# A change to a kernel

A Trainium2 kernel in Tile. Each change is traced through the code before it is run; then its result is given, and at the end why.

## The inputs

From the reference program:

~~~python
kernel_name = 'mk_adj_resnorm_d4_adj_128_d8a973'
~~~

The reference program's inputs, by name, type and shape:

~~~text
x: float32 [16, 1024, 128]
adj: float32 [16, 1024, 1024]
nodemask: int32 [16, 1024]
L0_gnn_W_w: float32 [128, 128]
L0_gnn_W_b: float32 [128]
L0_gnn_A: float32 [128, 128]
L0_gnn_gate_w: float32 [1, 256]
L0_gnn_gate_b: float32 [1]
L1_gnn_Wr1: float32 [128, 128]
L1_gnn_Wx1: float32 [128, 128]
L1_gnn_b1: float32 [128]
L1_gnn_g1: float32 [128]
L1_gnn_be1: float32 [128]
L1_gnn_Wr2: float32 [128, 128]
L1_gnn_Wx2: float32 [128, 128]
L1_gnn_b2: float32 [128]
L1_gnn_g2: float32 [128]
L1_gnn_be2: float32 [128]
L1_gnn_Wr3: float32 [128, 128]
L1_gnn_Wx3: float32 [128, 128]
L1_gnn_b3: float32 [128]
L1_gnn_g3: float32 [128]
L1_gnn_be3: float32 [128]
L1_gnn_Wl: float32 [384, 128]
L1_gnn_bl: float32 [128]
L2_gnn_W_w: float32 [128, 128]
L2_gnn_W_b: float32 [128]
L2_gnn_A: float32 [128, 128]
L2_gnn_ig_w: float32 [1, 256]
L2_gnn_ig_b: float32 [1]
L2_gnn_fg_w: float32 [1, 256]
L2_gnn_fg_b: float32 [1]
L2_gnn_og_w: float32 [1, 256]
L2_gnn_og_b: float32 [1]
L3_gnn_W0: float32 [128, 128]
L3_gnn_b0: float32 [128]
L3_gnn_W1: float32 [128, 128]
L3_gnn_b1: float32 [128]
L3_gnn_W2: float32 [128, 128]
L3_gnn_b2: float32 [128]
~~~

## The kernel

This version passes the check below. Parts that the changes do not touch are left out, as marked.

~~~python
from contextlib import ExitStack
from itertools import islice
import concourse.bass as bass
import concourse.tile as tile
from concourse import mybir
from concourse._compat import with_exitstack
from concourse.masks import make_identity
F32 = mybir.dt.float32
F16 = mybir.dt.float16
F32R = mybir.dt.float32r
BF16 = mybir.dt.bfloat16
I32 = mybir.dt.int32
# ... lines 13 to 15 left out
OP = mybir.AluOpType
AX = mybir.AxisListType
PSUM = bass.MemoryType.PSUM
DRAM = bass.MemoryType.DRAM
P = 128
# ... lines 21 to 28 left out
def general_kernel(ctx: ExitStack, tc: tile.TileContext, t: dict, out: bass.AP):
    nc = tc.nc
    B, N, D = t["x"].shape
    NT = N // P
    H2 = N // 512
    BT = B * NT
    consts = ctx.enter_context(tc.tile_pool(name="g_consts", bufs=1))
    dram = ctx.enter_context(tc.tile_pool(name="g_dram", bufs=1, space=DRAM))
    identf = consts.tile([P, P], F32, name="identf")
    make_identity(nc, identf)
    identb = consts.tile([P, P], BF16, name="identb")
    nc.vector.tensor_copy(identb, identf)
    onesf = consts.tile([P, P], F32, name="onesf")
    nc.vector.memset(onesf, 1.0)
    mhalf = consts.tile([P, NT], F32, name="mhalf")
    nc.vector.memset(mhalf, -0.5)
    half = consts.tile([P, 1], F32, name="half")
# ... lines 46 to 52 left out
    mf = consts.tile([P, BT], F32, name="mf")
    mok = consts.tile([P, BT], F32, name="mok")
    moff = consts.tile([P, BT], F32, name="moff")
    deg = consts.tile([P, BT], F32, name="deg")
    dinv = consts.tile([P, BT], F32, name="dinv")
    bn_ab = [consts.tile([P, 2], F32, name=f"bn_ab{l}") for l in range(3)]
    def nat(ap):
        return ap.rearrange("(t p) d -> p t d", p=P)
    def row_bcast(pool, src, n, name):
        v = pool.tile([P, n], F32, name=name)
        nc.sync.dma_start(v, bass.AP(tensor=src.tensor, offset=src.offset, ap=[[0, P], [1, n]]))
        return v
    def column(pool, src, name):
        v = pool.tile([P, 1], F32, name=name)
        nc.sync.dma_start(v, bass.AP(tensor=src.tensor, offset=src.offset, ap=[[1, P], [1, 1]]))
        return v
    def matrix(pool, src, name):
        v = pool.tile([P, P], F32, name=name)
        nc.sync.dma_start(v, src)
        return v
    def transposed(pool, psum, src, name):
        v = pool.tile([P, P], F32, name=name)
        p = psum.tile([P, P], F32, name="wtr", tag="tr")
        nc.tensor.transpose(p, src, identf)
        nc.vector.tensor_copy(v, p)
        return v
    def transpose_tiles(psum, src, tag="w"):
        p = psum.tile([P, N], F32, name="ptr", tag=tag)
        for i in range(NT):
            s = src[:, i, :] if len(src.shape) == 3 else src[:, i * P:(i + 1) * P]
# ... lines 83 to 90 left out
    def tiles3(ap):
        return ap.rearrange("p (t d) -> p t d", d=P)
    def per_row(v):
        return v[:, :, None].to_broadcast([P, NT, P])
    def per_col(v):
        return v[:, None, :].to_broadcast([P, NT, P])
# ... lines 97 to 118 left out
    def attention_tile(work, small, psum, acc, jt, hT, G, hn, aT, masked_sum):
# ... lines 120 to 126 left out
        else:
            nc.vector.tensor_scalar(msk, aT, 0.0, None, op0=OP.is_gt)
            nc.vector.tensor_tensor(em, e, msk, op=OP.mult)
            nc.vector.tensor_reduce(mx, em, AX.X, OP.max)
# ... lines 131 to 142 left out
    def attention_operands(work, psum, xT, WT, bcol, As):
        hT = work.tile([P, N], F32, name="hT")
        nc.scalar.activation(hT, wide_matmul(psum, WT, xT), AF.Identity, bias=bcol)
# ... lines 146 to 148 left out
        nc.scalar.copy(G, wide_matmul(psum, As, hT))
# ... lines 150 to 156 left out
    with tc.tile_pool(name="m_sb", bufs=1) as sb, tc.tile_pool(name="m_ps", bufs=1, space=PSUM) as ps:
# ... lines 158 to 169 left out
    with ExitStack() as ph:
        wts = ph.enter_context(tc.tile_pool(name="l0_w", bufs=1))
        work = ph.enter_context(tc.tile_pool(name="l0_work", bufs=1))
        small = ph.enter_context(tc.tile_pool(name="l0_small", bufs=3))
        ps_t = ph.enter_context(tc.tile_pool(name="l0_pt", bufs=2, space=PSUM))
        ps_w = ph.enter_context(tc.tile_pool(name="l0_pw", bufs=2, space=PSUM))
        ps_a = ph.enter_context(tc.tile_pool(name="l0_pa", bufs=1, space=PSUM))
        W0T = transposed(wts, ps_t, matrix(wts, t["L0_gnn_W_w"], "l0W"), "l0WT")
        b0 = column(wts, t["L0_gnn_W_b"], "l0b")
        As0 = symmetric(wts, ps_t, matrix(wts, t["L0_gnn_A"], "l0A"), "l0As")
        gw = wts.tile([P, 2], F32, name="l0gw")
        with nc.allow_non_contiguous_dma(reason="a vector of 256"):
            nc.sync.dma_start(gw, t["L0_gnn_gate_w"].rearrange("o (h d) -> d (o h)", d=P))
        gb = row_bcast(wts, t["L0_gnn_gate_b"], 1, "l0gb")
        gbh = wts.tile([P, 1], F32, name="l0gbh")
        nc.vector.tensor_scalar(gbh, gb, 0.5, None, op0=OP.mult)
        for b in range(B):
            xn = work.tile([P, NT, P], F32, name="xn", bufs=2)
            nc.sync.dma_start(xn, nat(t["x"][b]))
            xT = work.tile([P, N], F32, name="xT")
            nc.scalar.copy(xT, transpose_tiles(ps_w, xn))
            hT, hn, G = attention_operands(work, ps_w, xT, W0T, b0, As0)
            acc = ps_a.tile([P, N], F32, name="acc")
            degp = small.tile([P, NT, NT], F32, name="degp", bufs=2)
            for jt in range(NT):
# ... lines 195 to 198 left out
                for h in range(H2):
# ... lines 200 to 202 left out
                    nc.scalar.copy(aT[:, h * 512:(h + 1) * 512], p)
                nc.scalar.dma_start(adjT_d[b][js, :], aT)
                nc.vector.tensor_scalar(C[b][:, :, js], an, 0.0, None, op0=OP.is_gt)
                nc.vector.tensor_reduce(degp[:, jt, :], an, AX.X, OP.add)
                attention_tile(work, small, ps_w, acc, jt, hT, G, hn, aT, True)
            nc.vector.tensor_reduce(deg[:, b * NT:(b + 1) * NT], degp.rearrange("p j i -> p i j"), AX.X, OP.add)
            hpT = work.tile([P, N], F32, name="hpT")
            nc.scalar.activation(hpT, acc, AF.Relu)
            pz = ps_t.tile([P, NT], F32, name="pz", tag="tr")
            for i in range(NT):
                c = slice(i * P, (i + 1) * P)
                nc.tensor.matmul(pz[:, i:i + 1], xT[:, c], gw[:, 0:1], start=True, stop=False)
                nc.tensor.matmul(pz[:, i:i + 1], hpT[:, c], gw[:, 1:2], start=False, stop=True)
            co = small.tile([P, NT], F32, name="co")
            nc.scalar.activation(co, pz, AF.Tanh, scale=0.5, bias=gbh)
            nc.vector.tensor_scalar(co, co, 0.5, 0.5, op0=OP.mult, op1=OP.add)
            php = tiles3(transpose_tiles(ps_w, hpT))
            r = work.tile([P, NT, P], F32, name="r")
            nc.vector.tensor_sub(r, xn, php)
            nc.vector.tensor_mul(r, r, per_row(co))
            nc.vector.tensor_add(xn, xn, php)
            nc.gpsimd.tensor_tensor(r, r, xn, op=OP.add)
            layernorm(small, r)
            nc.gpsimd.dma_start(nat(x1_d[b]), r)
    with tc.tile_pool(name="d_sb", bufs=1) as sb, tc.tile_pool(name="d_ps", bufs=1, space=PSUM) as ps:
# ... lines 228 to 234 left out
        nc.gpsimd.tensor_tensor(dg, dg, mhalf[:, 0:1].to_broadcast([P, BT]), op=OP.pow)
# ... lines 236 to 244 left out
        small = ph.enter_context(tc.tile_pool(name="dl_small", bufs=2))
# ... lines 246 to 357 left out
    for l, s in enumerate(H_STEPS):
        with ExitStack() as ph:
            wts = ph.enter_context(tc.tile_pool(name=f"l1{s}_w", bufs=1))
            work = ph.enter_context(tc.tile_pool(name=f"l1{s}_work", bufs=2))
            small = ph.enter_context(tc.tile_pool(name=f"l1{s}_small", bufs=2))
            ps_w = ph.enter_context(tc.tile_pool(name=f"l1{s}_pw", bufs=2, space=PSUM))
# ... lines 364 to 366 left out
            bB = row_bcast(wts, t[f"L1_gnn_b{s}"], P, "bB")
            gcol = column(wts, t[f"L1_gnn_g{s}"], "gcol")
            becol = column(wts, t[f"L1_gnn_be{s}"], "becol")
            stats = wts.tile([P, B * H2, 6], F32, name="stats")
            for b in range(B):
                hn = work.tile([P, NT, P], F32, name="hn")
                hT = work.tile([P, N], F32, name="hT")
                if l == 0:
                    nc.sync.dma_start(hn, nat(x1_d[b]))
                    nc.scalar.copy(hT, transpose_tiles(ps_w, hn))
                else:
# ... lines 378 to 380 left out
                    nc.scalar.copy(hn.rearrange("p t d -> p (t d)"), transpose_tiles(ps_w, hT))
                rdeg = work.tile([P, N], F32, name="rdeg")
                if l:
                    nc.sync.dma_start(rdeg, bass.AP(tensor=rdeg_d[b].tensor, offset=rdeg_d[b].offset,
# ... lines 385 to 436 left out
    with ExitStack() as ph:
        wts = ph.enter_context(tc.tile_pool(name="l2_w", bufs=1))
        work = ph.enter_context(tc.tile_pool(name="l2_work", bufs=1))
        small = ph.enter_context(tc.tile_pool(name="l2_small", bufs=3))
        ps_w = ph.enter_context(tc.tile_pool(name="l2_pw", bufs=2, space=PSUM))
        ps_a = ph.enter_context(tc.tile_pool(name="l2_pa", bufs=1, space=PSUM))
        ps_t = ph.enter_context(tc.tile_pool(name="l2_pt", bufs=2, space=PSUM))
        Wl = wts.tile([P, 3, P], F32, name="Wl")
        nc.sync.dma_start(Wl, nat(t["L1_gnn_Wl"]))
        blB = row_bcast(wts, t["L1_gnn_bl"], P, "blB")
        W2T = transposed(wts, ps_t, matrix(wts, t["L2_gnn_W_w"], "l2W"), "l2WT")
        b2 = column(wts, t["L2_gnn_W_b"], "l2b")
        As2 = symmetric(wts, ps_t, matrix(wts, t["L2_gnn_A"], "l2A"), "l2As")
        gw = wts.tile([P, 2, 3], F32, name="l2gw")
        gb = wts.tile([P, 3], F32, name="l2gb")
        for i, n in enumerate(("ig", "fg", "og")):
            with nc.allow_non_contiguous_dma(reason="a vector of 256"):
                nc.sync.dma_start(gw[:, :, i], t[f"L2_gnn_{n}_w"].rearrange("o (h d) -> d (o h)", d=P))
            src = t[f"L2_gnn_{n}_b"]
            nc.sync.dma_start(gb[:, i:i + 1], bass.AP(tensor=src.tensor, offset=src.offset, ap=[[0, P], [1, 1]]))
# ... lines 457 to 459 left out
        c0 = column(wts, t["L3_gnn_b0"], "c0")
        c1 = column(wts, t["L3_gnn_b1"], "c1")
        c2 = column(wts, t["L3_gnn_b2"], "c2")
        def elu(src, bcol, name):
            lo = work.tile([P, N], F32, name="elo", tag="elo")
            hi = work.tile([P, N], F32, name=name, tag="ehi", bufs=2)
            if bcol is None:
                nc.vector.tensor_scalar(lo, src, 0.0, None, op0=OP.min)
                nc.scalar.activation(hi, src, AF.Relu)
            else:
                nc.vector.tensor_scalar(lo, src, bcol, 0.0, op0=OP.add, op1=OP.min)
                nc.scalar.activation(hi, src, AF.Relu, bias=bcol)
# ... lines 472 to 474 left out
        def propagate(zT, U, aT, db, dB):
            pz = ps_w.tile([P, NT, P], F32, name="pz", tag="w")
            for i in range(NT):
                nc.tensor.matmul(pz[:, i, :], zT[:, i * P:(i + 1) * P], U, start=True, stop=True)
            zn = work.tile([P, NT, P], F32, name="zn")
            nc.vector.tensor_mul(zn, pz, per_row(db))
# ... lines 481 to 488 left out
        for b in range(B):
            bs = slice(b * NT, (b + 1) * NT)
            hb = []
            for l in range(3):
# ... lines 493 to 495 left out
                hb.append(h)
            xn = work.tile([P, NT, P], F32, name="xn", bufs=2)
            nc.sync.dma_start(xn, nat(x1_d[b]))
            py = ps_w.tile([P, NT, P], F32, name="py", tag="w")
# ... lines 500 to 508 left out
            nc.gpsimd.tensor_tensor(xn, xn, yn, op=OP.add)
            layernorm(small, xn)
            xT = work.tile([P, N], F32, name="xT")
            nc.scalar.copy(xT, transpose_tiles(ps_w, xn))
            hT, hn, G = attention_operands(work, ps_w, xT, W2T, b2, As2)
            acc = ps_a.tile([P, N], F32, name="acc", tag="acc")
            aT = []
            for jt in range(NT):
# ... lines 517 to 520 left out
                aT.append(a)
            hpT = work.tile([P, N], F32, name="hpT")
            nc.scalar.activation(hpT, acc, AF.Relu)
            pg = ps_t.tile([P, NT, 3], F32, name="pg", tag="tr")
            for i in range(NT):
                c = slice(i * P, (i + 1) * P)
                nc.tensor.matmul(pg[:, i, :], xT[:, c], gw[:, 0, :], start=True, stop=False)
                nc.tensor.matmul(pg[:, i, :], hpT[:, c], gw[:, 1, :], start=False, stop=True)
            gt = small.tile([P, NT, 3], F32, name="gt")
            nc.vector.tensor_add(gt, pg, gb[:, None, :].to_broadcast([P, NT, 3]))
            nc.scalar.activation(gt, gt, AF.Tanh, scale=0.5)
            nc.vector.tensor_scalar(gt, gt, 0.5, 0.5, op0=OP.mult, op1=OP.add)
            php = tiles3(transpose_tiles(ps_w, hpT))
            yn = work.tile([P, NT, P], F32, name="yn")
            f = work.tile([P, NT, P], F32, name="f")
            nc.vector.tensor_mul(yn, php, per_row(gt[:, :, 0]))
            nc.vector.tensor_mul(f, xn, per_row(gt[:, :, 1]))
# ... lines 538 to 540 left out
            nc.vector.tensor_mul(yn, yn, per_row(gt[:, :, 2]))
            nc.gpsimd.tensor_tensor(xn, xn, yn, op=OP.add)
            layernorm(small, xn)
            xT = work.tile([P, N], F32, name="xT")
            nc.scalar.copy(xT, transpose_tiles(ps_w, xn))
            dB = work.tile([P, N], F32, name="dB")
            nc.sync.dma_start(dB, bass.AP(tensor=dinv_d.tensor, offset=dinv_d.offset + b * N, ap=[[0, P], [1, N]]))
            h = elu(wide_matmul(ps_w, U0, xT), c0, "h0")
# ... lines 549 to 552 left out
            nc.vector.tensor_add(xn, xn, tiles3(transpose_tiles(ps_w, r)))
            layernorm(small, xn)
            nc.gpsimd.dma_start(nat(out[b]), xn)
@with_exitstack
def fast_kernel(ctx: ExitStack, tc: tile.TileContext, t: dict, out: bass.AP, flag: bass.AP):
    nc = tc.nc
    B, N, D = t["x"].shape
    NT = N // P
    H2 = N // 512
    BT = B * NT
    consts = ctx.enter_context(tc.tile_pool(name="consts", bufs=1))
    dram = ctx.enter_context(tc.tile_pool(name="dram", bufs=1, space=DRAM))
    identf = consts.tile([P, P], F32, name="identf")
    make_identity(nc, identf)
    identb = consts.tile([P, P], BF16, name="identb")
    nc.vector.tensor_copy(identb, identf)
    onesf = consts.tile([P, 1], F32, name="onesf")
    nc.vector.memset(onesf, 1.0)
    mhalf = consts.tile([P, NT], F32, name="mhalf")
    nc.vector.memset(mhalf, -0.5)
    half = consts.tile([P, 1], F32, name="half")
    nc.vector.memset(half, 0.5)
    adj8_d = [dram.tile([P, NT, N // 4], F32, name=f"adj8_d{b}") for b in range(B)]
    dil8_d = [dram.tile([P, NT, N // 4], F32, name=f"dil8_d{b}") for b in range(B)]
    ag_d = [dram.tile([D, N], F32, name=f"ag_d{b}") for b in range(B)]
    x1_d = [dram.tile([N, D], F32, name=f"x1_d{b}") for b in range(B)]
    hT_d = [[dram.tile([D, N], F32, name=f"h{l}T_d{b}") for b in range(B)] for l in range(3)]
    rdeg_d = [dram.tile([NT, P], F32, name=f"rdeg_d{b}") for b in range(B)]
    dinv_d = dram.tile([BT, P], F32, name="dinv_d")
    mf = consts.tile([P, BT], F32, name="mf")
# ... lines 583 to 589 stand in the diff
    zeros = mx0
    nodeg = consts.tile([P, B], F32, name="nodeg")
    nc.vector.memset(nodeg, 1.0)
    nomem = consts.tile([P, 1], F32, name="nomem")
    bn_ab = [consts.tile([P, 2], F32, name=f"bn_ab{l}") for l in range(3)]
    def nat(ap):
        return ap.rearrange("(t p) d -> p t d", p=P)
    def row_bcast(pool, src, n, name):
        v = pool.tile([P, n], F32, name=name)
        nc.sync.dma_start(v, bass.AP(tensor=src.tensor, offset=src.offset, ap=[[0, P], [1, n]]))
        return v
    def column(pool, src, name):
        v = pool.tile([P, 1], F32, name=name)
        nc.sync.dma_start(v, bass.AP(tensor=src.tensor, offset=src.offset, ap=[[1, P], [1, 1]]))
        return v
    def matrix(pool, src, name):
        v = pool.tile([P, P], F32, name=name)
        nc.sync.dma_start(v, src)
        return v
    def transposed(pool, psum, src, name, tag="tr"):
        v = pool.tile([P, P], F32, name=name)
        p = psum.tile([P, P], F32, name="wtr", tag=tag)
        nc.tensor.transpose(p, src, identf)
        nc.vector.tensor_copy(v, p)
        return v
    def transpose_tiles(psum, src, tag="w"):
        p = psum.tile([P, N], F32, name="ptr", tag=tag)
        for i in range(NT):
            s = src[:, i, :] if len(src.shape) == 3 else src[:, i * P:(i + 1) * P]
# ... lines 619 to 625 left out
        return p
    def tiles3(ap):
        return ap.rearrange("p (t d) -> p t d", d=P)
    def per_row(v):
        return v[:, :, None].to_broadcast([P, NT, P])
    def per_col(v):
        return v[:, None, :].to_broadcast([P, NT, P])
    def power_mhalf(pool, v, floor=None, add=None, name="rst"):
        n = v.shape[1]
        r = pool.tile([P, n], F32, name=name)
        if add is not None:
            nc.vector.tensor_scalar(r, v, add, None, op0=OP.add)
        else:
            nc.vector.tensor_scalar(r, v, floor, None, op0=OP.max)
        nc.gpsimd.tensor_tensor(r, r, mhalf[:, :n], op=OP.pow)
        return r
    def halves(psum, tag="h"):
        for h in range(H2):
            p = psum.tile([P, 512], F32, name="ph", tag=tag)
            yield p, slice(h * 512, (h + 1) * 512), range(h * 4, h * 4 + 4)
    def turned(psum, src, tag="h"):
        for p, c, blocks in halves(psum, tag):
            for i, k in enumerate(blocks):
                s = src[:, k, :] if len(src.shape) == 3 else src[:, k * P:(k + 1) * P]
                nc.tensor.transpose(p[:, i * P:(i + 1) * P], s, identf)
            yield p, c, slice(blocks[0], blocks[-1] + 1)
    def products(psum, *pairs):
        for p, c, _ in halves(psum):
# ... lines 654 to 659 stand in the diff
        st = small.tile([P, NT, 6], F32, name="ln_st")
        mv = small.tile([P, NT, 2], F32, name="ln_mv")
        for i in range(NT):
            nc.vector.bn_stats(st[:, i, :], r[:, i, :])
        for i in range(NT):
            nc.vector.bn_aggr(mv[:, i, :], st[:, i, :])
        rstd = power_mhalf(small, mv[:, :, 1], add=LN_EPS, name="ln_rstd")
        nb = small.tile([P, NT], F32, name="ln_nb")
        nc.vector.scalar_tensor_tensor(nb, mv[:, :, 0], -1.0, rstd, op0=OP.mult, op1=OP.mult)
        for i in range(NT):
            nc.scalar.activation(r[:, i, :], r[:, i, :], AF.Identity, scale=rstd[:, i:i + 1], bias=nb[:, i:i + 1])
    class Batch:
        pass
    def take_turns(streams):
        while streams:
            streams = [s for s in streams if next(s, streams) is not streams]
    def in_turn(before, attention, after, ahead=1, state=None):
        state = state or [Batch() for _ in range(B)]
        take_turns([before(state[b], b) for b in range(ahead)])
        for b in range(B - 1):
            streams = [attention(state[b], b)]
            if b:
                streams.append(after(state[b - 1], b - 1))
            if b + 1 >= ahead:
                streams.append(before(state[b + 1], b + 1))
            take_turns(streams)
        last, beside = attention(state[B - 1], B - 1), after(state[B - 2], B - 2)
        for i, _ in enumerate(last):
# ... lines 688 to 696 left out
    with tc.tile_pool(name="m_sb", bufs=1) as sb, tc.tile_pool(name="m_ps", bufs=1, space=PSUM) as ps:
# ... lines 698 to 705 left out
    upper = consts.tile([P, P], BF16, name="upper")
# ... lines 707 to 709 left out
    upper8 = consts.tile([P, P], FP8, name="upper8")
    nc.vector.tensor_copy(upper8, upper, saturate=False)
    step = consts.tile([P, P + 512], BF16, name="step")
    nc.vector.memset(step, 2.0)
    nc.vector.scalar_tensor_tensor(step[:, :P], upper, 2.0, identb, op0=OP.mult, op1=OP.add)
    step0 = consts.tile([P, P], BF16, name="step0")
    nc.vector.tensor_copy(step0, step[:, :P])
    nc.vector.memset(step0[:, 0:1], 2.0)
    onec = consts.tile([P, 1], BF16, name="onec")
    nc.vector.memset(onec, 1.0)
    twos = step[:, P:]
    negone = consts.tile([P, 1], F32, name="negone")
    nc.vector.memset(negone, -1.0)
    off = consts.tile([P, NT, B], F32, name="off")
    nc.vector.tensor_scalar(off, mok.rearrange("p (b k) -> p k b", k=NT), -1.0, 1.0e5, op0=OP.add, op1=OP.mult)
    carry_ctx, carry2_ctx = ExitStack(), ExitStack()
    Yq = []
    for ctx_, side in ((carry_ctx, "left"), (carry2_ctx, "right")):
        pool = ctx_.enter_context(tc.tile_pool(name=f"carry_{side}", bufs=1, side=side))
        Yq += [pool.tile([P, QB, NT, N], FP8, name=f"carry{len(Yq) + i}") for i in range(B // QB // 2)]
    Y = [Yq[b // QB][:, b % QB] for b in range(B)]
    with ExitStack() as ph:
        wts = ph.enter_context(tc.tile_pool(name="l0_w", bufs=1))
        ps_w = ph.enter_context(tc.tile_pool(name="l0_pw", bufs=2, space=PSUM))
        ps_a = ph.enter_context(tc.tile_pool(name="l0_pa", bufs=1, space=PSUM))
        ps_h = ph.enter_context(tc.tile_pool(name="l0_ph", bufs=2, space=PSUM))
        with tc.tile_pool(name="l0_raw", bufs=1) as raw:
            W0T = transposed(wts, ps_h, matrix(raw, t["L0_gnn_W_w"], "l0W"), "l0WT", "h")
            As0 = symmetric(wts, ps_h, matrix(raw, t["L0_gnn_A"], "l0A"), "l0As", "h")
# ... lines 739 to 747 stand in the diff
        nbig = wts.tile([P, 1], F32, name="l0nbig")
        nc.vector.memset(nbig, -BIG)
        def before(s, b):
            s.xn = work.tile([P, NT, P], F32, name="xn", bufs=3)
            nc.sync.dma_start(s.xn, nat(t["x"][b]))
            for it in range(NT):
                c = b * NT + it
                an = work.tile([P, N], F32, name="an", bufs=2)
                nc.sync.dma_start(an, t["adj"][b][it * P:(it + 1) * P, :])
                ab = work.tile([P, N], BF16, name="ab", bufs=2)
                nc.scalar.activation(ab, an, AF.Copy, accum_out=deg[:, c:c + 1])
                chk = work.tile([P, N], FP8, name="chk")
                nc.vector.scalar_tensor_tensor(chk, an, 0.0, an, op0=OP.is_gt, op1=OP.not_equal,
                                               accum_out=other[:, c:c + 1], saturate=False)
                pt = ps_h.tile([P, NT, P], BF16, name="pt", tag="h")
                for jt in range(NT):
                    nc.tensor.transpose(pt[:, jt, :], ab[:, jt * P:(jt + 1) * P], identb)
                nc.vector.tensor_scalar(Y[b][:, :, it * P:(it + 1) * P], pt, 0.0, None, op0=OP.is_gt, saturate=False)
                if it == 1:
                    xT = work.tile([P, N], F32, name="xT")
                    for p, c, _ in turned(ps_h, s.xn):
                        nc.scalar.copy(xT[:, c], p)
                elif it == 3:
# ... lines 771 to 785 stand in the diff
                        nc.vector.tensor_copy(s.hn[:, c], p)
                yield
            nc.gpsimd.dma_start(adj8_d[b], Y[b].bitcast(F32))
        def attention(s, b):
            s.acc = ps_a.tile([P, N], F32, name="acc")
            for jt in range(NT):
                js = slice(jt * P, (jt + 1) * P)
                c = b * NT + jt
                mx = mx0[:, c:c + 1]
                msk = work.tile([P, N], BF16, name="msk", bufs=2)
                nc.scalar.activation(msk, Y[b][:, jt, :], AF.Identity, scale=BIG, bias=nbig)
                e = wide_matmul(ps_w, s.hT[:, js], s.G)
                em = work.tile([P, N], F32, name="em", bufs=2)
                nc.vector.tensor_tensor_reduce(em, e, msk, 1.0, -3.0e38, op0=OP.add, op1=OP.max, accum_out=mx)
                nmx = small.tile([P, 1], F32, name="nmx")
                nc.vector.tensor_scalar(nmx, mx, -1.0, None, op0=OP.mult)
                sm = small.tile([P, 1], F32, name="sm")
                nc.scalar.activation(em, em, AF.Exp, bias=nmx, accum_out=sm)
                rs = small.tile([P, 1], F32, name="rs")
                nc.vector.reciprocal(rs, sm)
                hs = small.tile([P, P], F32, name="hs")
                nc.vector.tensor_scalar(hs, s.hn[:, js], rs, None, op0=OP.mult)
                for h in range(H2):
                    c = slice(h * 512, (h + 1) * 512)
                    nc.tensor.matmul(s.acc[:, c], hs, em[:, c], start=(jt == 0), stop=(jt == NT - 1))
                yield
        def after(s, b):
            hpT = work.tile([P, N], F32, name="hpT")
# ... lines 814 to 820 stand in the diff
            cx = small.tile([P, NT], F32, name="cx")
            nc.vector.tensor_scalar(cx, co, 0.5, 1.5, op0=OP.mult, op1=OP.add)
            nc.vector.tensor_scalar(co, co, -0.5, 0.5, op0=OP.mult, op1=OP.add)
            yield
            r = work.tile([P, NT, P], F32, name="r")
            nc.vector.tensor_mul(s.xn, s.xn, per_row(cx))
            for p, c, k in turned(ps_h, hpT):
                nc.vector.tensor_mul(r[:, k, :], tiles3(p), half_rows(co[:, k]))
            nc.vector.tensor_add(s.xn, s.xn, r)
            yield
            normed(small, s.xn)
            nc.gpsimd.dma_start(nat(x1_d[b]), s.xn)
            yield
        in_turn(before, attention, after)
    with ExitStack() as ph:
        sb = ph.enter_context(tc.tile_pool(name="dl_sb", bufs=2))
        small = ph.enter_context(tc.tile_pool(name="dl_small", bufs=3))
        ps_s = ph.enter_context(tc.tile_pool(name="dl_ps", bufs=3, space=PSUM))
        ps_c = ph.enter_context(tc.tile_pool(name="dl_pc", bufs=2, space=PSUM))
        ps_b = ph.enter_context(tc.tile_pool(name="dl_pb", bufs=2, space=PSUM))
        ps_d = ph.enter_context(tc.tile_pool(name="dl_pd", bufs=1, space=PSUM))
        nc.vector.tensor_scalar(mx0, mx0, -1.0e15, None, op0=OP.is_lt)
        nc.vector.tensor_reduce(nomem, mx0, AX.X, OP.max)
        nc.vector.tensor_scalar(deg, deg, 1.0, 1.0, op0=OP.add, op1=OP.max)
        nc.gpsimd.tensor_tensor(dinv, deg, mhalf[:, 0:1].to_broadcast([P, BT]), op=OP.pow)
        pt = ps_s.tile([BT, P], F32, name="pt", tag="s")
        nc.tensor.transpose(pt, dinv, identf)
        dt = sb.tile([BT, P], F32, name="dt", bufs=1)
        nc.vector.tensor_copy(dt, pt)
# ... lines 850 to 852 left out
        def per_member(v):
            return v[:, :, None].to_broadcast([P, v.shape[1], P])
        def prepare(st, k, g):
# ... lines 856 to 863 left out
            for q in range(GB // QB):
# ... lines 865 to 869 left out
                nc.vector.tensor_tensor(words(uY), words(Yg[:, :, k, ks]),
                                        words(upper8)[:, None, :].to_broadcast([P, QB, P // 4]), op=OP.bitwise_and)
# ... lines 872 to 900 left out
        def fixed_point(st, k, g):
# ... lines 902 to 925 left out
            nc.vector.tensor_tensor(bad[:, 0, k, gs], ti, prev, op=OP.not_equal)
# ... lines 927 to 944 left out
            nc.vector.tensor_tensor(bad[:, 1, k, gs], en, mk, op=OP.not_equal)
# ... lines 946 to 975 left out
            start = prepare(*then) if then else None
            for i in range(GB):
                removal(*now, i)
                yield
                if then and i % QB == QB - 1:
                    next(start)
                    yield
        G2 = B // GB
        steps = [(Batch(), k, g) for k in range(NT) for g in range(G2)]
        for s in steps[:G2]:
            for _ in prepare(*s):
                pass
        for i in range(len(steps) + 1):
            streams = [fixed_point(*steps[i])] if i < len(steps) else []
            if i:
                streams.append(removals(steps[i - 1], steps[i - 1 + G2] if i - 1 + G2 < len(steps) else None))
            take_turns(streams)
    class Layers23:
        def __init__(self):
            self.ctx = ExitStack()
            self.wts = self.ctx.enter_context(tc.tile_pool(name="l2_w", bufs=1, side="right", reuse_waits="tile"))
            self.ins = self.ctx.enter_context(tc.tile_pool(name="l2_in", bufs=1, side="right", reuse_waits="tile"))
            self.state = [Batch() for _ in range(B)]
        def weights(self, ps_h):
            wts = self.wts
            self.Wl = wts.tile([P, 3, P], F32, name="Wl")
            nc.sync.dma_start(self.Wl, nat(t["L1_gnn_Wl"]))
            self.blcol = column(wts, t["L1_gnn_bl"], "blcol")
# ... lines 1004 to 1015 stand in the diff
            self.nbig = wts.tile([P, 1], F32, name="nbig")
            nc.vector.memset(self.nbig, -BIG)
        def take_norms(self, psum):
            pc = psum.tile([P, 1], F32, name="pc", tag="h")
            for l in range(3):
                nc.tensor.matmul(pc, self.Wl[:, l, :], bn_ab[l][:, 1:2], start=(l == 0), stop=(l == 2))
            nc.vector.tensor_add(self.blcol, self.blcol, pc)
            for l in range(3):
                nc.vector.tensor_scalar(self.Wl[:, l, :], self.Wl[:, l, :], bn_ab[l][:, 0:1], None, op0=OP.mult)
        def load(self, s, b):
            s.A8 = self.ins.tile([P, NT, N], FP8, name="A8", bufs=3)
            nc.sync.dma_start(s.A8.bitcast(F32), adj8_d[b])
            s.hb = []
            for l in range(3):
                h = self.ins.tile([P, N], F32, name=f"hb{l}")
                nc.sync.dma_start(h, hT_d[l][b])
                s.hb.append(h)
            s.xn = self.ins.tile([P, NT, P], F32, name="xn", bufs=3)
            nc.sync.dma_start(s.xn, nat(x1_d[b]))
    with ExitStack() as ph:
        wts = ph.enter_context(tc.tile_pool(name="l1_w", bufs=1))
        work = ph.enter_context(tc.tile_pool(name="l1_work", bufs=2))
        carry2_ctx.close()
        wide_ctx = ExitStack()
        wide_pool = wide_ctx.enter_context(tc.tile_pool(name="l1_wide", bufs=1, side="right", reuse_waits="tile"))
        small = ph.enter_context(tc.tile_pool(name="l1_small", bufs=2))
        ps_h = ph.enter_context(tc.tile_pool(name="l1_ph", bufs=4, space=PSUM))
        ps_a = ph.enter_context(tc.tile_pool(name="l1_pa", bufs=4, space=PSUM))
        def split(n):
            hi = work.tile([P, NT, P], F32R, name="hi")
            lo = work.tile([P, NT, P], F32R, name="lo", bufs=1)
            nc.scalar.copy(hi, n)
# ... lines 1048 to 1056 left out
        def widened(A):
            for h in range(H2):
                c = slice(h * 512, (h + 1) * 512)
                for i in range(NT // 2):
# ... lines 1061 to 1063 left out
                    else:
                        nc.scalar.copy(a, A[:, 2 * i:2 * i + 2, c])
# ... lines 1066 to 1076 left out
        class Step:
            def __init__(self, l, before):
# ... lines 1079 to 1082 left out
                self.bcol = column(wts, t[f"L1_gnn_b{s}"], f"b{s}")
                self.gcol = column(wts, t[f"L1_gnn_g{s}"], f"gcol{s}")
                self.becol = column(wts, t[f"L1_gnn_be{s}"], f"becol{s}")
# ... lines 1086 to 1090 left out
            def take_norm(self):
# ... lines 1092 to 1094 left out
                pc = ps_h.tile([P, 1], F32, name="pc", tag="h")
# ... lines 1096 to 1126 left out
            def load_rdeg(self, b):
                st = self.batches[b]
                st.rdeg = work.tile([P, N], F32, name="rdeg", bufs=3)
                nc.sync.dma_start(st.rdeg, bass.AP(tensor=rdeg_d[b].tensor, offset=rdeg_d[b].offset,
                                                   ap=[[0, P], [1, N]]))
            def first(self, b):
                st = self.batches[b]
                row = work.tile([1, N], F16, name="row", bufs=1)
                for acc, c in degree_product(st.A):
                    nc.scalar.copy(row[:, c], acc[0:1, :])
                d16 = small.tile([NT, P], F16, name="d16", bufs=1)
                nc.gpsimd.dma_start(d16, row)
                nc.vector.tensor_reduce(nodeg[:NT, b:b + 1], d16, AX.X, OP.min)
# ... lines 1140 to 1146 left out
                for p, c, _ in turned(ps_h, st.x):
                    nc.scalar.copy(st.hT[:, c], p)
# ... lines 1149 to 1156 left out
            def out(self, b):
                st = self.batches[b]
                oT = work.tile([P, N], F32, name="oT")
                for p, c in products(ps_h, (self.Wx, st.hT), (self.Wr, st.ag)):
# ... lines 1161 to 1164 left out
                for p, c, k in turned(*((ps_a, oT, "acc") if self.l == 2 else (ps_h, oT))):
                    nc.scalar.activation(oT[:, c], p, AF.Square)
                    nc.vector.tensor_reduce(ss[:, k], tiles3(oT[:, c]), AX.X, OP.add)
                    turns.append((p, k))
# ... lines 1169 to 1172 left out
                for p, k in turns:
                    nc.vector.scalar_tensor_tensor(st.n[:, k, :], tiles3(p), 0.0, half_rows(rn[:, k]),
                                                   op0=OP.max, op1=OP.mult)
                yield
            def keep(self, b):
                st = self.batches[b]
                nT = work.tile([P, N], F32, name="nT", tag="hi" if self.l == 2 else "oT")
                for p, c, k in turned(ps_h, st.n):
                    nc.scalar.copy(nT[:, c], p)
# ... lines 1182 to 1194 left out
        before = None
        left = []
        lag = 0, 0, 1
        for l in range(3):
# ... lines 1199 to 1207 left out
            for i in range(B + lag[l]):
                streams, left = left, []
                if i + 1 + lead < B:
                    streams.append(step.load(i + 1 + lead))
                if l == 0 and i + 1 < B:
                    streams.append(step.first(i + 1))
                if i < B:
                    streams.append(outs[i] if l < 2 else islice(outs[i], 1))
                if l == 2 and i:
                    streams.append(outs[i - 1])
                if i > lag[l]:
                    streams.append(step.keep(i - 1 - lag[l]))
                take_turns(streams)
                if l == 2 and i == 0:
                    wide_ctx.close()
                    l2 = Layers23()
                elif l == 2 and i == B - 4:
                    l2.weights(ps_h)
                elif l == 2 and i == B - 3:
                    l2.load(l2.state[0], 0)
# ... lines 1228 to 1234 left out
    with ExitStack() as ph:
        work = ph.enter_context(tc.tile_pool(name="l2_work", bufs=1, reuse_waits="tile"))
        small = ph.enter_context(tc.tile_pool(name="l2_small", bufs=3, reuse_waits="tile"))
        ps_w = ph.enter_context(tc.tile_pool(name="l2_pw", bufs=2, space=PSUM, reuse_waits="tile"))
        ps_a = ph.enter_context(tc.tile_pool(name="l2_pa", bufs=1, space=PSUM, reuse_waits="tile"))
        ps_h = ph.enter_context(tc.tile_pool(name="l2_ph", bufs=2, space=PSUM, reuse_waits="tile"))
        W2T, b2, As2, gw, gb, nbig, blcol, Wl = l2.W2T, l2.b2, l2.As2, l2.gw, l2.gb, l2.nbig, l2.blcol, l2.Wl
        (U0, U1, U2), (c0, c1, c2) = l2.U, l2.c
        l2.take_norms(ps_h)
        def wide(name, bufs=1, dtype=F32):
            return work.tile([P, N], dtype, name=name, bufs=bufs)
        def rows(name, bufs=1, dtype=F32):
            return work.tile([P, NT, P], dtype, name=name, bufs=bufs)
        def elu(hi, src, bcol):
            lo = work.tile([P, src.shape[1]], F32, name="elo", bufs=2)
            if bcol is None:
                nc.scalar.activation(lo, src, AF.Exp)
                nc.vector.tensor_scalar(lo, lo, 1.0, -1.0, op0=OP.min, op1=OP.add)
                nc.vector.tensor_tensor(hi, src, lo, op=OP.max)
            else:
                nc.scalar.activation(lo, src, AF.Exp, bias=bcol)
                nc.vector.tensor_scalar(lo, lo, 1.0, -1.0, op0=OP.min, op1=OP.add)
                nc.vector.scalar_tensor_tensor(hi, src, bcol, lo, op0=OP.add, op1=OP.max)
        def scaled_parts(zT, U, db):
            zn = rows("zn")
            hi, lo = rows("zhi", 2, F32R), rows("zlo", 2, F32R)
            for p, c, blocks in halves(ps_h):
                k = slice(blocks[0], blocks[-1] + 1)
                for i, j in enumerate(blocks):
                    nc.tensor.matmul(p[:, i * P:(i + 1) * P], zT[:, j * P:(j + 1) * P], U, start=True, stop=True)
                z = zn[:, k, :]
                nc.vector.tensor_mul(z, tiles3(p), half_rows(db[:, k]))
                nc.scalar.copy(hi[:, k, :], z)
                nc.vector.tensor_sub(lo[:, k, :], z, hi[:, k, :].bitcast(F32))
            return hi, lo
        def propagated(parts, A, dB):
            r = wide("prop")
            for p, c, _ in halves(ps_h):
                for i, part in enumerate(parts):
                    for jt in range(NT):
                        nc.tensor.matmul(p, part[:, jt, :], A[:, jt, c], start=(jt == 0 and i == 0),
                                         stop=(jt == NT - 1 and i == 1))
                nc.vector.tensor_mul(r[:, c], p, dB[:, c])
            return r
        def before(s, b):
            if b:
                l2.load(s, b)
            yield
            yT = wide("yT")
            for p, c in products(ps_h, *((Wl[:, l, :], s.hb[l]) for l in range(3))):
                nc.scalar.activation(yT[:, c], p, AF.Identity, bias=blcol)
            yn = rows("yn", 2)
            for p, c, k in turned(ps_h, yT):
                nc.vector.tensor_mul(yn[:, k, :], tiles3(p), half_rows(mf[:, b * NT + k.start:b * NT + k.stop]))
            nc.vector.tensor_add(s.xn, s.xn, yn)
# ... lines 1290 to 1301 stand in the diff
            for p, c in products(ps_h, (As2, s.hT)):
                nc.scalar.copy(s.G[:, c], p)
            s.hn = wide("hn", 2)
            for p, c, _ in turned(ps_h, s.hT):
                nc.vector.tensor_copy(s.hn[:, c], p)
            yield
        def attention(s, b):
            s.acc = ps_a.tile([P, N], F32, name="acc")
            for jt in range(NT):
                js = slice(jt * P, (jt + 1) * P)
                msk = wide("msk", 3, BF16)
                i = b * NT + jt
                zs = zeros[:, i:i + 1]
                nc.scalar.activation(msk, s.A8[:, jt, :], AF.Identity, scale=BIG, bias=nbig, accum_out=zs)
                nc.vector.tensor_scalar(zs, zs, -1.0 / BIG, None, op0=OP.mult)
                e = wide_matmul(ps_w, s.hT[:, js], s.G)
                em = wide("em", 3)
                mx = small.tile([P, 1], F32, name="mx")
                nc.vector.tensor_tensor_reduce(em, e, msk, 1.0, 0.0, op0=OP.add, op1=OP.max, accum_out=mx)
                nmx = small.tile([P, 1], F32, name="nmx")
                nc.vector.tensor_scalar(nmx, mx, -1.0, None, op0=OP.mult)
                sm = small.tile([P, 1], F32, name="sm")
                nc.scalar.activation(em, em, AF.Exp, bias=nmx, accum_out=sm)
                ex = small.tile([P, 1], F32, name="ex")
                nc.scalar.activation(ex, nmx, AF.Exp)
                nc.vector.scalar_tensor_tensor(sm, ex, zs, sm, op0=OP.mult, op1=OP.add)
                rs = small.tile([P, 1], F32, name="rs")
                nc.vector.reciprocal(rs, sm)
                hs = small.tile([P, P], F32, name="hs")
                nc.vector.tensor_scalar(hs, s.hn[:, js], rs, None, op0=OP.mult)
                for h in range(H2):
                    c = slice(h * 512, (h + 1) * 512)
                    nc.tensor.matmul(s.acc[:, c], hs, em[:, c], start=(jt == 0), stop=(jt == NT - 1))
                yield
        def after(s, b):
            hpT = wide("hpT")
            nc.scalar.activation(hpT, s.acc, AF.Relu)
# ... lines 1339 to 1348 stand in the diff
            for p, c, k in turned(ps_h, hpT):
                nc.vector.tensor_mul(yn[:, k, :], tiles3(p), half_rows(gt[:, k, 0]))
            f = rows("x3T")
            nc.vector.tensor_mul(f, s.xn, per_row(gt[:, :, 1]))
            nc.vector.tensor_add(yn, yn, f)
            nc.scalar.activation(yn, yn, AF.Tanh, scale=0.5)
            nc.scalar.activation(yn, yn, AF.Tanh, scale=0.5, bias=half)
            nc.vector.tensor_mul(yn, yn, per_row(gt[:, :, 2]))
            nc.vector.tensor_add(s.xn, s.xn, yn)
            yield
            normed(small, s.xn)
            diag = bass.AP(tensor=s.A8.tensor, offset=s.A8.offset, ap=[list(s.A8.ap[0]), [N + P, NT], [1, P]])
            nc.vector.tensor_tensor(diag, diag, identb[:, None, :].to_broadcast([P, NT, P]), op=OP.add, saturate=False)
            dB = wide("dB")
            nc.sync.dma_start(dB, bass.AP(tensor=dinv_d.tensor, offset=dinv_d.offset + b * N, ap=[[0, P], [1, N]]))
            yield
            A = work.tile([P, NT, N], F32R, name="A")
            for jt in range(NT // 2):
                nc.scalar.copy(A[:, jt, :], s.A8[:, jt, :])
            db = dinv[:, b * NT:(b + 1) * NT]
            x3T = wide("x3T")
            for p, c, _ in turned(ps_h, s.xn):
                nc.scalar.copy(x3T[:, c], p)
            h0 = wide("ehi", 2)
            for p, c in products(ps_h, (U0, x3T)):
                elu(h0[:, c], p, c0)
            h1 = wide("ehi", 2)
            for h in range(H2):
                c = slice(h * 512, (h + 1) * 512)
# ... lines 1378 to 1384 left out
            h2 = wide("ehi", 2)
# ... lines 1386 to 1394 left out
            for p, c, k in turned(ps_h, r):
                nc.vector.tensor_add(s.xn[:, k, :], s.xn[:, k, :], tiles3(p))
            normed(small, s.xn)
            nc.gpsimd.dma_start(nat(out[b]), s.xn)
            yield
        in_turn(before, attention, after, 2, l2.state)
    l2.ctx.close()
    with tc.tile_pool(name="f_sb", bufs=1) as sb, tc.tile_pool(name="f_ps", bufs=1, space=PSUM) as ps:
# ... lines 1403 to 1407 left out
        for i, v in enumerate((bad.rearrange("p a k b -> p (a k b)"), past.rearrange("p k b -> p (k b)"), other, nomem, nodeg, mok, zeros)):
            nc.vector.tensor_reduce(bms[:, i:i + 1], v, AX.X, OP.max)
        bm = sb.tile([P, 1], F32, name="bm")
        nc.vector.tensor_reduce(bm, bms, AX.X, OP.max)
# ... lines 1412 to 1414 left out
def kernel_body(tc: tile.TileContext, t: dict, out: bass.AP):
    nc = tc.nc
    with tc.tile_pool(name="flag", bufs=1) as pool:
# ... lines 1418 to 1437 left out
~~~

## The check

Each version is built for the chip and then run in the instruction-level simulator with its race detector on. The run must end, and the outputs must be finite and agree with the reference within bounds. A version can fail by a data race, a semaphore race, a deadlock, NaN or inf, wrong values, a read of memory that it has not written, or a refusal by the build. The simulator fills memory that was never written with NaN and refuses most reads of bytes that still belong to an earlier tile. Tile gives a tile its slot at its first write; tiles of one tag take their slots in the order in which the code first writes them, while other ready work may be reordered; a deadlock over slots is found when the kernel is built. The race detector takes semaphore waits and drains, with what follows from them, as order. Queue order serves between TensorE's matmuls and transposes, except in the row-tile case below; on another engine it does not order a compute instruction's write after an earlier compute instruction's read, whatever the distance. It also counts as data races, when nothing orders them, two engines on one PSUM bank and 32-partition quadrant, reads included; two matmuls from different row tiles of one tiling mode into one bank and quadrant; and two Pool instructions in which different Q7 cores both read or both write the same 16 partitions, the cores being counted from each operand's start partition. A wait on an engine's compute instruction covers its earlier compute instructions. Most reads of SBUF or PSUM bytes last written under another tensor's name are refused, padding included.

## Change 1, to the kernel above

~~~diff
--- before.py
+++ after.py
@@ -583,7 +583,7 @@
     mok = consts.tile([P, BT], F32, name="mok")
     deg = consts.tile([P, BT], F32, name="deg")
     dinv = deg
-    bad = consts.tile([P, 2, NT, B], F32, name="bad")
+    bad = consts.tile([P, 2, NT, B], BF16, name="bad")
     past = consts.tile([P, NT - 2, B], F32, name="past")
     other = consts.tile([P, BT], F32, name="other")
     mx0 = consts.tile([P, BT], F32, name="mx0")
@@ -654,6 +654,11 @@
             for i, (W, x) in enumerate(pairs):
                 nc.tensor.matmul(p, W, x[:, c], start=(i == 0), stop=(i == len(pairs) - 1))
             yield p, c
+    def gate(out, x, g, tmp):
+        nc.gpsimd.tensor_tensor(tmp, x, g[:, None, :].to_broadcast([P, NT, P]), op=OP.mult)
+        for n in (64, 32):
+            nc.gpsimd.tensor_tensor(tmp[:, :, :n], tmp[:, :, :n], tmp[:, :, n:2 * n], op=OP.add)
+        nc.vector.tensor_reduce(out, tmp[:, :, :32], AX.X, OP.add)
     def half_rows(v):
         return v[:, :, None].to_broadcast([P, 4, P])
     def normed(small, r):
@@ -739,9 +744,8 @@
         work = ph.enter_context(tc.tile_pool(name="l0_work", bufs=1))
         small = ph.enter_context(tc.tile_pool(name="l0_small", bufs=2))
         b0 = column(wts, t["L0_gnn_W_b"], "l0b")
-        gw = wts.tile([P, 2], F32, name="l0gw")
-        with nc.allow_non_contiguous_dma(reason="a vector of 256"):
-            nc.sync.dma_start(gw, t["L0_gnn_gate_w"].rearrange("o (h d) -> d (o h)", d=P))
+        gxr = row_bcast(wts, t["L0_gnn_gate_w"][0, :P], P, "l0gxr")
+        gw = column(wts, t["L0_gnn_gate_w"][0, P:], "l0gw")
         gb = row_bcast(wts, t["L0_gnn_gate_b"], 1, "l0gb")
         gbh = wts.tile([P, 1], F32, name="l0gbh")
         nc.vector.tensor_scalar(gbh, gb, 0.5, None, op0=OP.mult)
@@ -771,15 +775,12 @@
                     s.hT = work.tile([P, N], F32, name="hT", bufs=2)
                     for p, c in products(ps_h, (W0T, xT)):
                         nc.scalar.activation(s.hT[:, c], p, AF.Identity, bias=b0)
-                    pz = ps_h.tile([P, NT], F32, name="pz", tag="h")
-                    for i in range(NT):
-                        nc.tensor.matmul(pz[:, i:i + 1], xT[:, i * P:(i + 1) * P], gw[:, 0:1], start=True, stop=True)
-                    s.gx = small.tile([P, NT], F32, name="gx")
-                    nc.vector.tensor_copy(s.gx, pz)
                 elif it == 5:
                     s.G = work.tile([P, N], F32, name="G", bufs=2)
                     for p, c in products(ps_h, (As0, s.hT)):
                         nc.scalar.copy(s.G[:, c], p)
+                    s.gx = small.tile([P, NT], F32, name="gx")
+                    gate(s.gx, s.xn, gxr, work.tile([P, NT, P], F32, name="r"))
                 elif it == 7:
                     s.hn = work.tile([P, N], F32, name="hn")
                     for p, c, _ in turned(ps_h, s.hT):
@@ -814,7 +815,7 @@
             nc.scalar.activation(hpT, s.acc, AF.Relu)
             pz = ps_h.tile([P, NT], F32, name="pz", tag="h")
             for i in range(NT):
-                nc.tensor.matmul(pz[:, i:i + 1], hpT[:, i * P:(i + 1) * P], gw[:, 1:2], start=True, stop=True)
+                nc.tensor.matmul(pz[:, i:i + 1], hpT[:, i * P:(i + 1) * P], gw, start=True, stop=True)
             co = small.tile([P, NT], F32, name="co")
             nc.vector.tensor_add(co, pz, s.gx)
             nc.scalar.activation(co, co, AF.Tanh, scale=0.5, bias=gbh)
@@ -1004,12 +1005,13 @@
             self.W2T = transposed(wts, ps_h, matrix(wts, t["L2_gnn_W_w"], "l2W"), "l2WT", "h")
             self.b2 = column(wts, t["L2_gnn_W_b"], "l2b")
             self.As2 = symmetric(wts, ps_h, matrix(wts, t["L2_gnn_A"], "l2A"), "l2As", "h")
-            self.gw = wts.tile([P, 2, 3], F32, name="l2gw")
+            self.gxr = []
+            self.gw = wts.tile([P, 3], F32, name="l2gw")
             self.gb = wts.tile([P, 3], F32, name="l2gb")
             for i, n in enumerate(("ig", "fg", "og")):
-                with nc.allow_non_contiguous_dma(reason="a vector of 256"):
-                    nc.sync.dma_start(self.gw[:, :, i], t[f"L2_gnn_{n}_w"].rearrange("o (h d) -> d (o h)", d=P))
-                src = t[f"L2_gnn_{n}_b"]
+                w, src = t[f"L2_gnn_{n}_w"], t[f"L2_gnn_{n}_b"]
+                self.gxr.append(row_bcast(wts, w[0, :P], P, f"l2gxr{i}"))
+                nc.sync.dma_start(self.gw[:, i:i + 1], bass.AP(tensor=w.tensor, offset=w.offset + P, ap=[[1, P], [1, 1]]))
                 nc.sync.dma_start(self.gb[:, i:i + 1], bass.AP(tensor=src.tensor, offset=src.offset, ap=[[0, P], [1, 1]]))
             self.U = [matrix(wts, t[f"L3_gnn_W{i}"], f"U{i}") for i in range(3)]
             self.c = [column(wts, t[f"L3_gnn_b{i}"], f"c{i}") for i in range(3)]
@@ -1290,12 +1292,15 @@
             yield
             normed(small, s.xn)
             yield
-            s.xT = wide("xT", 2)
+            xT = wide("xT", 2)
             for p, c, _ in turned(ps_h, s.xn):
-                nc.scalar.copy(s.xT[:, c], p)
+                nc.scalar.copy(xT[:, c], p)
+            s.gx = small.tile([P, 3, NT], F32, name="gx")
+            for g in range(3):
+                gate(s.gx[:, g, :], s.xn, l2.gxr[g], tiles3(wide("yT")))
             yield
             s.hT = wide("hT", 2)
-            for p, c in products(ps_h, (W2T, s.xT)):
+            for p, c in products(ps_h, (W2T, xT)):
                 nc.scalar.activation(s.hT[:, c], p, AF.Identity, bias=b2)
             yield
             s.G = wide("G", 2)
@@ -1339,10 +1344,10 @@
             pg = ps_h.tile([P, NT, 3], F32, name="pg", tag="h")
             for i in range(NT):
                 c = slice(i * P, (i + 1) * P)
-                nc.tensor.matmul(pg[:, i, :], s.xT[:, c], gw[:, 0, :], start=True, stop=False)
-                nc.tensor.matmul(pg[:, i, :], hpT[:, c], gw[:, 1, :], start=False, stop=True)
+                nc.tensor.matmul(pg[:, i, :], hpT[:, c], gw, start=True, stop=True)
             gt = small.tile([P, NT, 3], F32, name="gt")
             nc.vector.tensor_add(gt, pg, gb[:, None, :].to_broadcast([P, NT, 3]))
+            nc.vector.tensor_add(gt, gt, s.gx.rearrange("p g t -> p t g"))
             nc.scalar.activation(gt, gt, AF.Tanh, scale=0.5)
             nc.vector.tensor_scalar(gt, gt, 0.5, 0.5, op0=OP.mult, op1=OP.add)
             yn = rows("yn", 2)
~~~

### Trace

1. Hunks in order.
- `bad` goes from F32 to BF16, shape [P, 2, NT, B] kept.
- New helper `gate`: three Pool instructions on `tmp`, then a Vector reduce into `out`.
- L0 weights: `gxr` [P,128] row broadcast of the first half of the gate row; `gw` becomes a [P,1] column of the second half.
- L0 `before`: five lines using a `ps_h` tile are removed at `it == 3`; at `it == 5`, `s.gx` (tag "gx", 2 slots) comes from `gate` with a scratch tile tagged "r".
- L0 `after`: the matmul moving operand is `gw` itself.
- `Layers23.weights`: three `gxr` rows, `gw` [P,3], one column DMA per gate.
- L2 `before`: `s.xT` becomes local `xT`; `s.gx` [P,3,NT] is added, with scratch from tag "yT".
- L2 `after`: one matmul per block instead of two, plus a Vector add of the permuted `gx`.

2. `bad`. The printed writers are `tensor_tensor(bad[:, 0, k, gs], ti, prev, op=OP.not_equal)` and its twin for index 1. They yield 0 or 1, both exact in bf16. The reader reduces with `OP.max` into `bms`, one view at a time, so its dtype need not match `past`. Max is no accumulation, and SBUF writes of 2 bytes are legal. Any other use lies in unprinted lines.

3. `gate` arithmetic. The loop literals 64 and 32 are `n`. With n=64, columns 0..63 += 64..127; with n=32, columns 0..31 += 32..63. The reduce takes columns 0..31, so all 128 products are counted once. Output and second input are disjoint; output and first input are the same elements. `out` is [P,8] against [P,8,32] reduced on X. Shapes agree.

4. Can Pool instructions race across Q7 cores? Every operand starts at partition 0 and spans 128, so core k touches only 16k..16k+15 each time. The Trainium skill's GPSIMD page warns about partitions written by a different core; here the core is the same, and Tile also tracks the read-after-write on `tmp`. All operands are SBUF: `s.xn`, `gxr`, `tmp`, hence no PSUM operand on Pool. The Vector reduce is another engine and gets a semaphore from Tile.

5. L0 weight sources. `t["L0_gnn_gate_w"][0, :P]` has offset +0, and `row_bcast` builds `[[0, P], [1, n]]`. `[0, P:]` has offset +128, and `column` builds `[[1, P], [1, 1]]`. The old rearrange put h=0 in column 0 (multiplying xT) and h=1 in column 1 (multiplying hpT). The new split matches.

6. Does `s.xn` hold the right data at `it == 5`? It is DMA-loaded at the start of `before`, and the first overwrite is `tensor_mul(s.xn, s.xn, per_row(cx))` in `after` of the same batch. Tile orders that write after the Pool read. sum_d xn*w equals the old xT.T @ w.

7. Tag "r", one slot, now used by `before(b+1)` and `after(b-1)`. Could one generator hold it over a yield while the other asks? In `before`, it is created and last read inside the `it == 5` turn. In `after`, from `r = work.tile` through `tensor_add(s.xn, s.xn, r)` there is no yield. Uses never nest, and each waits only on code that precedes it. Both shapes are [P,8,128] F32.

8. L0 "gx" with two slots. before(0) takes slot 0, and before(1) takes slot 1 during attention(0). At step b=1, after(0) reads `s.gx` in round 0; before(2) asks in round 5. A middle step repeats this, and the last step has no `before`. No cycle.

9. Removed `pz` in `before`: its copy held a "h" slot and read `xT`. The remaining reader of `xT` is `products(ps_h, (W0T, xT))`, tracked by Tile; no hand-written wait disappears.

10. L2 weights. Each `gw[:, i:i + 1]` gets a [P,1] column at `w.offset + P`, in the same form as the `gb` DMA beneath it. All three columns are written before use. `l2.gxr` is filled before the L2 phase. The unpack `l2.gw` still names a live attribute.

11. L2 "yT", one slot. In segment two, `yT` is written, and `turned(ps_h, yT)` reads it last in that segment. After normalisation, three scratch tiles follow, each released by its own reduce, with no yield between. The first `take_turns([before(0), before(1)])` alternates whole segments. "xT" crosses one yield with both streams alive: two tiles, two slots. "gx" has three slots for at most three batches.

12. L2 result. `s.xn` after `normed` feeds both xT and the gate; the next write comes in `after`. `gx` is rearranged "p g t -> p t g" to [P,8,3], equal to `gt`. Gates ig, fg, og keep indices 0, 1, 2. `pg` matmuls each use start and stop and write three distinct columns; a later start clears bits, not data. Both additions precede Tanh.

13. Space, taking NT=8, N=1024 and B=16. L0: carries 131072, work 70656, constants 7008 (with `bad` at 512), weights 1696, small 2048, total 212480. The skill gives about 208 KiB, 212992. Growth here is +512 for `gxr` and −512 for `bad`, so net zero.

14. L2 phase: work 145408, inputs 49152, weights 6912, small 3552, constants 7008, total 212032, leaving 960 before unprinted tiles. Net growth is 1536 + 288 − 512 = 1312. That is close; the unprinted allocations prevent a proof. The L1 overlap with `l2_w` also grows and cannot be totalled.

15. Weighing: no ordering, value or slot fault appears. The riskiest new access is Pool writing the shared "r"/"yT" slots, closed by the absence of a yield inside each use (`nc.vector.tensor_add(s.xn, s.xn, r)` ends one) and Tile's tracked release. The remaining doubt is SBUF room in L1/L2. The forecast is a pass.

Verdict before the run: it passes the check (chance of passing: 85 in 100).

### Result

The version passed the check.

## Why change 1 passed

A near version was refused by the build:

~~~text
ValueError: Not enough space for pool "l2_small" with 3.46875 kb per partition, max_allocated=0 in MemoryType.SB. There was 0.21875 kb per partition left
  Pool allocated at kernel.py:1239
  line 1440, in kernel: kernel_body(tc, args, out)
  line 1422, in kernel_body: with tc.tile_pool(name="flag", bufs=1) as pool:
~~~

From that version to this one:

~~~diff
--- before.py
+++ after.py
@@ -1298,5 +1298,5 @@
             s.gx = small.tile([P, 3, NT], F32, name="gx")
             for g in range(3):
-                gate(s.gx[:, g, :], s.xn, l2.gxr[g], rows("gtmp"))
+                gate(s.gx[:, g, :], s.xn, l2.gxr[g], tiles3(wide("yT")))
             yield
             s.hT = wide("hT", 2)
~~~

The place that decides here is SBUF room when the L2 phase pools open. `gate` needs a scratch tile of [P, NT, P] F32: with NT = 8, 8 × 128 × 4 = 4096 bytes per partition. The passing line takes it from an existing tag, `tiles3(wide("yT"))`, so it adds no slot.

The near version wrote `rows("gtmp")`, a new tag in `l2_work`. Its build stopped at `l2_small`, which wanted 3.46875 kb (3552 bytes) with 0.21875 kb (224 bytes) left, 3328 too few. Returning 4096 gives 4320, so 768 bytes remain after `l2_small`. The rule comes from the message: a pool that does not fit is refused. The slot sharing by tag is in the code.

Sharing is sound. `yT` is last read by `turned(ps_h, yT)` before the norm, and each `gate` call finishes with its own `tensor_reduce`. No `yield` stands between the request and that reduce, so the other `before` stream cannot need the one slot in the middle.

On a chip. No chip run of this version is shown, and a pass in the simulator leaves that open.

The trace in hindsight. The forecast was right. Step 11 decided the sharing of "yT"; steps 13 and 14 addressed space, though the closing step named the shared slots as riskiest and left room in L1/L2 as the doubt. Step 9 has one slip that changes nothing: in the removed lines the matmuls into `pz` read `xT`, while the copy `nc.vector.tensor_copy(s.gx, pz)` read `pz`. Step 14's `l2_small` figure of 3552 bytes equals the message's 3.46875 kb. Its 960 bytes were counted from 212992 and before unprinted tiles; the message implies 768. The totals in steps 13 and 14 rest on B = 16 and NT = 8, which follow from `x` [16, 1024, 128]. The pass settles the fit in L0, L1 and L2 for the build.

To carry over. When a change adds a full-width scratch tile to a nearly full phase, add up the bytes of the new tag against what later pools need; if an old tag is reused instead, check that its last read precedes the request and that no yield splits the new use.
